# Accumulating the expert results directly in the output tensor instead of in a DRAM scratch tensor that is copied out at the end

A Trainium2 kernel in raw Bass, reviewed for correctness before it was run.

## The reference

~~~python
import numpy as np
import jax
import jax.numpy as jnp
def _softmax(x, axis=-1):
    return jax.nn.softmax(x, axis=axis)
def _gelu(x):
    return jax.nn.gelu(x, approximate=True)
def _silu(x):
    return jax.nn.silu(x)
def _sigmoid(x):
    return jax.nn.sigmoid(x)
def _layernorm(x, axis=-1, eps=1e-05):
    m = jnp.mean(x, axis=axis, keepdims=True)
    v = jnp.var(x, axis=axis, keepdims=True)
    return (x - m) / jnp.sqrt(v + eps)
def _scatter_add(tgt, idx, src, axis=0):
    return tgt.at[idx].add(src)
def _segment_sum(src, seg, n):
    return jax.ops.segment_sum(src, seg, n)
kernel_name = 'mk_gnn_ffn_d1_gnn_r32_8581ef'
def setup_inputs(seed: int=0):
    np.random.seed(seed)
    _w = jnp.asarray
    def _rec_inputs():
        import jax
        import jax.numpy as jnp
        _gk = jax.random.key(seed)
        x = -0.0003713 + 1 * jax.random.normal(jax.random.fold_in(_gk, 1), (3125, 256), jnp.float32)
        src = jax.random.randint(jax.random.fold_in(_gk, 2), (50000,), 0, 3125, jnp.int32)
        dst = jax.random.randint(jax.random.fold_in(_gk, 3), (50000,), 0, 3125, jnp.int32)
        _o = jnp.argsort(dst, stable=True)
        src = src[_o]
        dst = dst[_o]
        return (x, src, dst)
    x, src, dst = _rec_inputs()
    def _L0_gnn_setup():
        import jax, jax.numpy as jnp
        import numpy as np
        N = 50000
        E = 12500
        D_IN = 256
        D_HID = 256
        D_OUT = 256
        def _sage_conv(x, edge_index, W_l, W_r, b):
            src, dst = (edge_index[0], edge_index[1])
            msgs = x[src]
            agg_sum = jax.ops.segment_sum(msgs, dst, num_segments=x.shape[0])
            deg = jax.ops.segment_sum(jnp.ones((edge_index.shape[1],), x.dtype), dst, num_segments=x.shape[0])
            agg = agg_sum / jnp.maximum(deg, 1.0)[:, None]
            return agg @ W_l + x @ W_r + b
        key = jax.random.key(seed)
        ks = jax.random.split(key, 8)
        x = jax.random.normal(ks[0], (N, D_IN), dtype=jnp.float32)
        edge_index = jax.random.randint(ks[1], (2, E), 0, N, dtype=jnp.int64)
        def glorot(k, fan_in, fan_out):
            lim = float(np.sqrt(6.0 / (fan_in + fan_out)))
            return jax.random.uniform(k, (fan_in, fan_out), jnp.float32, -lim, lim)
        return {'x': x, 'edge_index': edge_index, 'W1_l': glorot(ks[2], D_IN, D_HID), 'W1_r': glorot(ks[3], D_IN, D_HID), 'b1': jnp.zeros((D_HID,), jnp.float32), 'W2_l': glorot(ks[4], D_HID, D_OUT), 'W2_r': glorot(ks[5], D_HID, D_OUT), 'b2': jnp.zeros((D_OUT,), jnp.float32)}
    _L0_gnn_all = _L0_gnn_setup()
    _L0_gnn_in = {k: v for k, v in _L0_gnn_all.items() if k in ('W1_l', 'W1_r', 'b1', 'W2_l', 'W2_r', 'b2')}
    del _L0_gnn_all
    def _L0_ffn_setup():
        import jax, jax.numpy as jnp
        import numpy as np
        NUM_EXPERTS = 8
        TOP_K = 2
        B, S, D = (8, 256, 256)
        def _moe(tokens, router_w, w1, b1, w2, b2):
            N = tokens.shape[0]
            E = router_w.shape[0]
            logits = tokens.astype(jnp.float32) @ router_w.astype(jnp.float32).T
            probs = jax.nn.softmax(logits, axis=-1)
            rw, re = jax.lax.top_k(probs, TOP_K)
            if TOP_K > 1:
                rw = rw / jnp.maximum(rw.sum(-1, keepdims=True), 1e-12)
            rw = rw.astype(tokens.dtype)
            combine = jnp.zeros((N, E), tokens.dtype).at[jnp.arange(N)[:, None], re].set(rw)
            out = tokens
            for e in range(E):
                h = jax.nn.gelu(tokens @ w1[e] + b1[e], approximate=False)
                y = h @ w2[e] + b2[e]
                out = out + combine[:, e:e + 1] * y
            return out
        key = jax.random.key(seed)
        ks = jax.random.split(key, 4)
        scale = 1.0 / np.sqrt(D).astype(np.float32)
        return {'input_embeddings': jax.random.normal(ks[0], (B, S, D), jnp.float32), 'router_w': jax.random.normal(ks[1], (NUM_EXPERTS, D), jnp.float32) * scale, 'w1': jax.random.normal(ks[2], (NUM_EXPERTS, D, D), jnp.float32) * scale, 'b1': jnp.zeros((NUM_EXPERTS, D), jnp.float32), 'w2': jax.random.normal(ks[3], (NUM_EXPERTS, D, D), jnp.float32) * scale, 'b2': jnp.zeros((NUM_EXPERTS, D), jnp.float32)}
    _L0_ffn_all = _L0_ffn_setup()
    _L0_ffn_in = {k: v for k, v in _L0_ffn_all.items() if k in ('router_w', 'w1', 'b1', 'w2', 'b2')}
    del _L0_ffn_all
    return {'x': x, 'src': src, 'dst': dst, 'L0_gnn_W1_l': _L0_gnn_in['W1_l'], 'L0_gnn_W1_r': _L0_gnn_in['W1_r'], 'L0_gnn_b1': _L0_gnn_in['b1'], 'L0_gnn_W2_l': _L0_gnn_in['W2_l'], 'L0_gnn_W2_r': _L0_gnn_in['W2_r'], 'L0_gnn_b2': _L0_gnn_in['b2'], 'L0_ffn_router_w': _L0_ffn_in['router_w'], 'L0_ffn_w1': _L0_ffn_in['w1'], 'L0_ffn_b1': _L0_ffn_in['b1'], 'L0_ffn_w2': _L0_ffn_in['w2'], 'L0_ffn_b2': _L0_ffn_in['b2']}
def reference(x, src, dst, L0_gnn_W1_l, L0_gnn_W1_r, L0_gnn_b1, L0_gnn_W2_l, L0_gnn_W2_r, L0_gnn_b2, L0_ffn_router_w, L0_ffn_w1, L0_ffn_b1, L0_ffn_w2, L0_ffn_b2):
    import jax
    import jax.numpy as jnp
    def _L0_gnn_ref(x, edge_index, W1_l, W1_r, b1, W2_l, W2_r, b2):
        import jax, jax.numpy as jnp
        import numpy as np
        N = 50000
        E = 12500
        D_IN = 256
        D_HID = 256
        D_OUT = 256
        def _sage_conv(x, edge_index, W_l, W_r, b):
            src, dst = (edge_index[0], edge_index[1])
            msgs = x[src]
            agg_sum = jax.ops.segment_sum(msgs, dst, num_segments=x.shape[0])
            deg = jax.ops.segment_sum(jnp.ones((edge_index.shape[1],), x.dtype), dst, num_segments=x.shape[0])
            agg = agg_sum / jnp.maximum(deg, 1.0)[:, None]
            return agg @ W_l + x @ W_r + b
        h = _sage_conv(x, edge_index, W1_l, W1_r, b1)
        h = jax.nn.relu(h)
        out = _sage_conv(h, edge_index, W2_l, W2_r, b2)
        return out
    def _L0_ffn_ref(input_embeddings, router_w, w1, b1, w2, b2):
        import jax, jax.numpy as jnp
        import numpy as np
        NUM_EXPERTS = 8
        TOP_K = 2
        B, S, D = (8, 256, 256)
        def _moe(tokens, router_w, w1, b1, w2, b2):
            N = tokens.shape[0]
            E = router_w.shape[0]
            logits = tokens.astype(jnp.float32) @ router_w.astype(jnp.float32).T
            probs = jax.nn.softmax(logits, axis=-1)
            rw, re = jax.lax.top_k(probs, TOP_K)
            if TOP_K > 1:
                rw = rw / jnp.maximum(rw.sum(-1, keepdims=True), 1e-12)
            rw = rw.astype(tokens.dtype)
            combine = jnp.zeros((N, E), tokens.dtype).at[jnp.arange(N)[:, None], re].set(rw)
            out = tokens
            for e in range(E):
                h = jax.nn.gelu(tokens @ w1[e] + b1[e], approximate=False)
                y = h @ w2[e] + b2[e]
                out = out + combine[:, e:e + 1] * y
            return out
        b, s, d = input_embeddings.shape
        tokens = input_embeddings.reshape(b * s, d)
        return _moe(tokens, router_w, w1, b1, w2, b2).reshape(b, s, d)
    edge_index = jnp.stack([src, dst])
    x = x + _L0_gnn_ref(_layernorm(x, axis=-1), edge_index, L0_gnn_W1_l, L0_gnn_W1_r, L0_gnn_b1, L0_gnn_W2_l, L0_gnn_W2_r, L0_gnn_b2)
    x = x + _L0_ffn_ref(_layernorm(x, axis=-1)[None], L0_ffn_router_w, L0_ffn_w1, L0_ffn_b1, L0_ffn_w2, L0_ffn_b2)[0]
    return x
_drawn_inputs = setup_inputs
def setup_inputs(seed=0):
    import zlib
    import numpy as np
    out = dict(_drawn_inputs(seed))
    spreads = {'L0_gnn_b1': (0.0, 0.1),
     'L0_gnn_b2': (0.0, 0.1),
     'L0_ffn_b1': (0.0, 0.378),
     'L0_ffn_b2': (0.0, 0.1)}
    factors = {}
    for name, (base, spread) in spreads.items():
        noise = np.random.default_rng([zlib.crc32(name.encode()), seed]).standard_normal(out[name].shape)
        drawn = base * np.exp(spread * noise) if base else spread * noise
        out[name] = jnp.asarray(drawn.astype(out[name].dtype))
    for name, factor in factors.items():
        out[name] = (out[name] * factor).astype(out[name].dtype)
    return out
~~~

## The kernel before

This version passed the check below.

Parts that the change does not touch are left out, as marked.

~~~python
from contextlib import ExitStack
import concourse.bass as bass
from concourse import mybir
F32 = mybir.dt.float32
F16 = mybir.dt.float16
I32 = mybir.dt.int32
U32 = mybir.dt.uint32
ALU = mybir.AluOpType
ACT = mybir.ActivationFunctionType
AX = mybir.AxisListType
RMAX = bass.bass_isa.ReduceOp.max
P = 128
EPS = 1e-5
EXPONENT_AT = 23
def build(nc, x, src, dst, w1l, w1r, b1, w2l, w2r, b2, router_w, ew1, eb1, ew2, eb2, out):
    N, D = x.shape
    E = src.shape[0]
    KD = D // P
    NT = -(-N // P)
    LAST = N - (NT - 1) * P
    WD = 5
    KEYS = NT * WD
    GW = 8
    HALF = 2
    OF_BANK = 4
    NW = NT * P // WD
    NGROUP = NW // GW
    WPP = P
    NG = NW // WPP
    PARTS = ((0, 3), (3, NG))
    NEED = [-(-(t + 1) * P // (GW * WD)) for t in range(NT)]
    LEAD = 2
    FIRST_GROUPS = NEED[LEAD - 1]
    X_PARTS = ((0, 2), (2, 6), (6, 12), (12, 18), (18, NT - 1), (NT - 1, NT))
    LN_PARTS = ((0, 2), (2, 6), (6, 12), (12, 18), (18, NT))
    DEG_AT = 400
    RUN = 125
    FIRSTS = 4
    CHUNK = FIRSTS * RUN
    NCH = E // CHUNK
    ALL_COLS = 400
    ALL_ROWS = E // ALL_COLS
    AC = NT * P + GW * WD
    SPARE_AT = NT * P
    NE = router_w.shape[0]
    TOPK = 2
    BATCH = 4
    FIRST_OF = (0, 4, 8, 12, 16, 20, 23)
    NB = len(FIRST_OF)
    IN_BATCH = [b - a for a, b in zip(FIRST_OF, FIRST_OF[1:] + (NT,))]
    KEPT = 2 * BATCH
    LAST_AT = (NB - 1) * BATCH + IN_BATCH[-1] - 1
    SUMS = 4
    REGION = N + P + (-(N + P)) % 16
    MAX_TILES = (TOPK * N) // P + NE
    MIN_TILES = (TOPK * N) // P
    XW = D + 8
    COEF, CHOSEN, NODE_ID = D, D + TOPK, D + 2 * TOPK
    ACC_ROWS = (NT + 1) * P
    ACC_PARTS = 5
    assert N % ACC_PARTS == 0
    MIN_QUADS = (TOPK * N) // P // 4
    MAX_QUADS = (MAX_TILES + 3) // 4
    assert 4 * MAX_QUADS + 4 <= MAX_TILES + 6
    NTAB = MAX_TILES + 6
    assert NCH <= P and NCH * CHUNK == E and ALL_ROWS <= P and ALL_ROWS * ALL_COLS == E
    assert max(IN_BATCH) <= BATCH and FIRST_OF[-1] + BATCH <= NB * BATCH
    assert NW == NG * WPP and NW * WD == NT * P and NGROUP * GW == NW and NEED[-1] == NGROUP and KEYS <= P and GW == 2 * OF_BANK and OF_BANK % HALF == 0 and OF_BANK * P == 512
    with ExitStack() as ctx:
        def sb(name, shape, dt):
            return ctx.enter_context(nc.sbuf_tensor(name, shape, dt))
        def sem(name):
            return ctx.enter_context(nc.semaphore(name))
        bank = [ctx.enter_context(nc.psum_tensor(f"bank{i}", [P, 512], F32)) for i in range(4, 8)]
        counts_ps = ctx.enter_context(nc.psum_tensor("counts_ps", [P, 4, 512], F32))
        z1_dram = nc.dram_tensor("z1_dram", (NT * P, D), F32, kind="Internal").ap()
        z2_dram = nc.dram_tensor("z2_dram", (NT * P, D), F32, kind="Internal").ap()
        y2_dram = nc.dram_tensor("y2_dram", (NT * P, 2 * D), F16, kind="Internal").ap()
        acc_dram = nc.dram_tensor("acc_dram", (ACC_ROWS, D), F32, kind="Internal").ap()
        xs_dram = nc.dram_tensor("xs_dram", (NE * REGION + P, XW), F32, kind="Internal").ap()
        adj = sb("adj", [P, NT, AC], F16)
        y = sb("y", [P, NT, 2 * D], F16)
        w = sb("w", [P, KD, 2 * D], F32)
        biases = sb("biases", [P, 2 * D], F32)
        b1b, b2b = biases[:, 0:D], biases[:, D:2 * D]
        ident = sb("ident", [P, P], F32)
        one_h = sb("one_h", [P, 1], F16)
        iota_4 = sb("iota_4", [P, P, HALF], F16)
        onehots = sb("onehots", [P, 2 * GW * (P + KEYS)], F16)
        oh_src = onehots[:, 0:2 * GW * P].rearrange("p (s c) -> p s c", s=2)
        oh_key = onehots[:, 2 * GW * P:].rearrange("p (s c) -> p s c", s=2)
        key_t = sb("key_t", [P, 2 * ALL_COLS], F16)
        lo_t = sb("lo_t", [P, 2 * ALL_COLS], F16)
        rows = sb("rows", [P, 4 * D], F32)
# ... lines 95 to 115 left out
        STEP = 4
        STEPS = ALL_COLS // STEP
# ... lines 118 to 121 left out
        adj_flat = adj[:, :, :].rearrange("p b c -> p (b c)")
        def early(shape, dt, parts=P):
            n = 1 if dt is F16 else 2
            for d in shape:
                n *= d
            a = adj_flat[0:parts, used[0]:used[0] + n].bitcast(dt)
            used[0] += n + n % 2
            assert used[0] <= NT * AC - AC
            return a.rearrange("p (a b) -> p a b", b=shape[1]) if len(shape) == 2 else a
        dchunk = early([CHUNK], I32, NCH)
# ... lines 132 to 186 left out
        tok = ([w_flat[:, k * XW:(k + 1) * XW] for k in range(2 * KD - 1)] + [lo_t[:, 0:2 * XW].bitcast(F32)]
               + [later([XW], F32) for _ in range(KEPT - 2 * KD)])
        pad_t = biases[:, 0:XW]
        meta = key_t[:, 2 * NTAB:2 * NTAB + 2 * NB * BATCH * (XW - D)].bitcast(F32).rearrange("p (t c) -> p t c", c=XW - D)
        uo = yo[:, :].bitcast(F32)
        tri = later_h([P])
        ones_h = later_h([P])
# ... lines 194 to 214 left out
        node = later([NB * BATCH], F32)
        assert oh_used[0] <= 2 * GW * (P + KEYS)
        FREE_TILES = 2 * KD * D // P
        ew1_sb, ew2_sb, eb_sb = (adj[:, n * NE:(n + 1) * NE, 0:2 * KD * D].bitcast(F32) for n in range(3))
        assert 3 * NE <= NT and KD == 2
        def ew(of, e, k):
            return of[:, bass.ds(e, 1), k * D:(k + 1) * D].rearrange("p a n -> p (a n)")
        moe_used = [2 * KD * D]
        def expert(shape, dt):
# ... lines 224 to 228 left out
            if moe_used[0] // AC != (moe_used[0] + n - 1) // AC:
                moe_used[0] = (moe_used[0] // AC + 1) * AC + 2 * KD * D
            assert moe_used[0] % AC + n <= AC
            return later(shape, dt, adj_flat, moe_used)
        xe = [[expert([XW], F32) for _ in range(2)] for _ in range(2)]
# ... lines 234 to 236 left out
        ge_t = [expert([D], F32) for _ in range(2)]
        ye = [[expert([D], F32) for _ in range(2)] for _ in range(2)]
        ysum = [expert([D], F32) for _ in range(2)]
        ids = [[expert([1], U32) for _ in range(2)] for _ in range(2)]
        match = [[expert([TOPK], F32) for _ in range(2)] for _ in range(2)]
        tab_c = expert([NTAB], F32)
# ... lines 243 to 253 left out
        first_all = expert([NE, NTAB], F32)
        tab_ef = expert([NTAB], F32)
        tab_ei = expert([NTAB // 2], I32)
        tab_fi = expert([NTAB], I32)
        tab_ri = expert([NTAB], I32)
        npair_i = expert([2], I32)
        names = ["edges_in", "x_in", "w_in", "consts", "iota", "first_ge", "firsts", "chunk_ix", "start_ix",
                 "keys", "keys_tr", "onehot", "counted", "adj_in", "wsq", "wnorm", "wsum", "wroot", "scaled",
                 "var_in", "rstd_in", "normed", "nrm_tr", "nrm_t_in", "projected", "hi_in", "yz_in",
                 "agg", "z_in", "h_in", "y2_out", "zx_taken", "sums_free", "logits_in", "tok_free", "pad_ok",
                 "flag_in", "flag_all", "tri_in", "rw_in", "u_ready", "u_out", "logits", "top", "expd",
                 "masks", "prefix", "slots", "flag_out", "all_in", "all_free", "all_keys", "all_onehot",
                 "all_counted", "y_free", "z2_last", "all_window", "all_kept", "all_done", "deg_eq", "deg_counted", "all_degrees",
                 "held", "pool_held", "pool_step", "z1_in", "table", "ends", "padded", "zeros", "meta_in",
                 "ew_in", "xe_tr", "xe_t_in", "hid", "hb_in", "ge_in", "ge_tr", "ge_t_in", "ye_ps", "ye_in",
                 "added", "out_done", "ysum_in", "rdeg_in"]
        S = {n: sem(n) for n in names}
        for n in ("wl_in", "wr_in", "w2_in", "b_in", "var1_in", "rstd1_in", "rel_in"):
            S[n] = sem(n)
        x1_in = [sem(f"x1_in{c}") for c in range(len(X_PARTS))]
        z_out = [sem(f"z_out{q}") for q in range(2)]
        DIRECT = 2
        CHUNKS = ((0, 5), (5, 10), (10, 15), (15, 20), (20, NT - DIRECT))
        NQ = len(CHUNKS)
        y2_in = [sem(f"y2_in{c}") for c in range(NQ)]
        chain = sem("dve_chain")
        chunk_in = [sem(f"chunk_in{q}") for q in range(2)]
        run_in = [sem(f"run_in{q}") for q in range(2)]
        scattered = [sem(f"scattered{q}") for q in range(2)]
        xe_in = [[sem(f"xe_in{s}{h}") for h in range(2)] for s in range(2)]
        ye_out = [[sem(f"ye_out{s}{h}") for h in range(2)] for s in range(2)]
        block = ctx.enter_context(nc.Block())
        runs_src = src[0:E].rearrange("(p c) -> p c", c=RUN)
# ... lines 287 to 296 left out
        lo_at = (counts_ps[0:RUN, 1, 0:sizes[0]], counts_ps[0:RUN, 3, sizes[1]:2 * sizes[1]])
        rel_at = (counts_ps[0:RUN, 2, 0:sizes[0]], counts_ps[0:RUN, 2, 0:sizes[1]])
        def tile_rows(ap, t):
            return ap[bass.ds(t * P, P), :]
        def all_z1(engine):
            for q in range(2):
                engine.wait_ge(z_out[q], 16 * len(range(q, NT, 2)))
        def groups_of(t):
            return range(NEED[t + LEAD - 1], NEED[t + LEAD]) if t + LEAD < NT else range(0)
        def pad_experts(engine, of):
            engine.wait_ge(S["ends"], 1)
            engine.wait_ge(S["zeros"], 1)
            for e in of:
                end = engine.value_load(end_i[0:1, e:e + 1], min_val=e * REGION, max_val=e * REGION + N)
                engine.dma_start(xs_dram[bass.ds(end, P), :], pad_t).then_inc(S["padded"], 16)
        def copy_out(engine, parts):
            engine.wait_ge(S["added"], 1)
            for c in parts:
                at = slice(c * (N // ACC_PARTS), (c + 1) * (N // ACC_PARTS))
                engine.dma_start(out[at, :], acc_dram[at, :]).then_inc(S["out_done"], 16)
        @block.sync
        def _(sp):
            def x_part(c):
                lo, hi = X_PARTS[c]
                sp.dma_start(yx[:, lo:hi, :], x[lo * P:hi * P, :].rearrange("(t p) n -> p t n", p=P)
                             ).then_inc(x1_in[c], 16)
            def weights(to, of, done):
                sp.dma_start(to, of.rearrange("(k p) n -> p k n", p=P)).then_inc(S[done], 16)
            x_part(0)
            sp.dma_start(dchunk, chunks).then_inc(S["edges_in"], 16)
            weights(w[:, :, 0:D], w1l, "wl_in")
            x_part(1)
            sp.dma_start(dnext[0:NCH - 1, 0:1], chunks[1:NCH, 0:1]).then_inc(S["edges_in"], 16)
            weights(w[:, :, D:2 * D], w1r, "wr_in")
            weights(w2_early, w2l, "w2_in")
# ... lines 332 to 335 left out
            sp.wait_ge(S["pad_ok"], 1)
            sp.dma_start(yx[0:LAST, NT - 1, :], x[(NT - 1) * P:N, :]).then_inc(x1_in[-1], 16)
            for t in range(NT):
                sp.wait_ge(S["z1_in"], t + 1)
# ... lines 340 to 354 left out
            def root_rows(t):
                sp.wait_ge(S["h_in"], t)
                sp.dma_start(zi[:, :], tile_rows(z1_dram, t)).then_inc(S["z_in"], 16)
            def rows_out(t):
                sp.wait_ge(S["yz_in"], t + 1 + NT)
                sp.dma_start(tile_rows(z2_dram, t), zt[:, :]).then_inc(S["y2_out"], 16)
                sp.dma_start(tile_rows(y2_dram, t), yo[:, :]).then_inc(S["y2_out"], 16)
            with sp.Fori(0, NT - DIRECT) as t:
                root_rows(t + 1)
                rows_out(t)
            root_rows(NT - 1)
            y2v = y2_dram.rearrange("(t p) c -> p t c", p=P)
            sp.wait_ge(S["y2_out"], 32 * (NT - DIRECT))
            for c, (lo, hi) in enumerate(CHUNKS):
                sp.wait_ge(S["y_free"], c + 1)
                sp.dma_start(y[:, lo:hi, 0:2 * D], y2v[:, lo:hi, :]).then_inc(y2_in[c], 16)
            sp.wait_ge(S["z2_last"], 16 * DIRECT)
            def node_tile(t):
                sp.wait_ge(S["zx_taken"], t + 1)
                sp.dma_start(zi[:, :], tile_rows(z2_dram, t + 1)).then_inc(S["z_in"], 16)
                sp.dma_start(xt[:, :], tile_rows(x, t + 1)).then_inc(S["x_in"], 16)
                sp.wait_ge(S["u_ready"], t + 1)
                sp.dma_start(tile_rows(acc_dram, t), uo).then_inc(S["u_out"], 16)
            with sp.Fori(0, FREE_TILES) as t:
                node_tile(t)
            with sp.Fori(0, NE) as e:
                node_tile(e + FREE_TILES)
                sp.wait_ge(S["agg"], NT + FREE_TILES)
                for to, w_e in ((ew1_sb, ew1), (ew2_sb, ew2)):
                    sp.dma_start(to[:, bass.ds(e, 1), :].rearrange("p a (k n) -> p (a k) n", n=D),
                                 w_e[bass.ds(e, 1), :, :].rearrange("a (k p) n -> p (a k) n", p=P)
                                 ).then_inc(S["ew_in"], 16)
                for n, b_e in enumerate((eb1, eb2)):
                    sp.dma_start(ew(eb_sb, e, n), b_e[bass.ds(e, 1), :].to_broadcast((P, D))).then_inc(S["ew_in"], 16)
            with sp.Fori(FREE_TILES + NE, NT - 2) as t:
                node_tile(t)
            sp.wait_ge(S["zx_taken"], NT - 1)
            sp.dma_start(zi[:, :], z2_dram[(NT - 1) * P:, :]).then_inc(S["z_in"], 16)
            sp.dma_start(xt[0:LAST, :], x[(NT - 1) * P:N, :]).then_inc(S["x_in"], 16)
            for t in range(NT - 2, NT):
                sp.wait_ge(S["u_ready"], t + 1)
                sp.dma_start(acc_dram[t * P:(t + 1) * P, :], uo).then_inc(S["u_out"], 16)
            pad_experts(sp, range(0, NE // 2))
            sp.wait_ge(S["table"], 1)
            quads = sp.value_load(npair_i[0:1, 0:1], min_val=MIN_QUADS, max_val=MAX_QUADS)
            def rows_of_pair(i):
                return [sp.value_load(tab_ri[0:1, bass.ds(i * 2 + h, 1)], min_val=0, max_val=NE * REGION)
                        for h in range(2)]
            def load_pair(i, s, rows_at=None):
                for h, row in enumerate(rows_at or rows_of_pair(i)):
                    sp.dma_start(xe[s][h], xs_dram[bass.ds(row, P), :]).then_inc(xe_in[s][h], 16)
            first_rows = rows_of_pair(0)
            sp.wait_ge(S["padded"], 16 * NE)
            for h in range(2):
                sp.wait_ge(ye_out[1][h], 16)
            for q in range(2):
                sp.wait_ge(scattered[q], 16 * TOPK * len(range(q, NT, 2)))
            load_pair(0, 0, first_rows)
            load_pair(1, 1)
            with sp.Fori(0, quads) as n:
                for s in range(2):
                    sp.wait_ge(S["xe_tr"], n * 2 + (s + 1))
                    sp.sem_inc(S["held"], 1)
                    sp.wait_ge(S["meta_in"], n * 4 + (2 * s + 2))
                    sp.sem_inc(S["held"], 1)
                    load_pair(n * 2 + (s + 2), s)
            copy_out(sp, range(0, 3))
            sp.wait_ge(S["out_done"], 16 * ACC_PARTS)
        @block.gpsimd
        def _(pool):
            g = nc.gpsimd
            g.iota(wstart, [[WD, NW]], base=0, channel_multiplier=0).then_inc(S["iota"], 1)
            g.iota(wlo_i, [[WD * WPP, NG]], base=-1, channel_multiplier=WD).then_inc(S["iota"], 1)
            g.iota(iota_4[:, :, :], [[1, P], [0, HALF]], base=1, channel_multiplier=0,
                   allow_small_or_imprecise_dtypes=True).then_inc(S["iota"], 1)
            pool.wait_ge(S["consts"], 1)
            g.affine_select(out=ident[:, :], in_=ident[:, :], compare_op=ALU.not_equal, fill=1.0, base=0,
                            pattern=[[-1, P]], channel_multiplier=1).then_inc(S["iota"], 1)
            def root_of(c):
                at = slice(*LN_PARTS[c])
                pool.wait_ge(S["var1_in"], c + 1)
                g.tensor_tensor(ln_scale[:, at], veps[:, at], minus_half[:, at], ALU.pow).then_inc(S["pool_step"], 1)
                pool.wait_ge(S["pool_step"], c + 1)
                g.tensor_tensor(ln_bias[:, at], ln_scale[:, at], nmean[:, at], ALU.mult).then_inc(S["rstd1_in"], 1)
            def run_gathers(part):
                pool.wait_ge(S["start_ix"], part + 1)
                for k in range(*PARTS[part]):
                    for r, v in ((run_d, runs_dst), (run_s, runs_src)):
                        g.indirect_dma_start(r[:, k, :], None, v,
                                             bass.IndirectOffsetOnAxis(ap=start_u[:, k:k + 1], axis=1)
                                             ).then_inc(run_in[part], 16)
            root_of(0)
            root_of(1)
            pool.wait_ge(S["chunk_ix"], 1)
            for part, (lo, hi) in enumerate(PARTS):
                for k in range(lo, hi):
                    g.indirect_dma_start(crow[:, k, :], None, runs_of_dst,
                                         bass.IndirectOffsetOnAxis(ap=row_u[:, k:k + 1], axis=0)
                                         ).then_inc(chunk_in[part], 16)
            root_of(2)
# ... lines 455 to 457 left out
            root_of(4)
            pool.wait_ge(S["flag_in"], len(PARTS))
            g.partition_all_reduce(flag_all[:, :], flag[:, :], P, RMAX).then_inc(S["flag_all"], 1)
            pool.wait_ge(S["counted"], NGROUP)
            g.iota(iota_ei, [[1, NE]], base=0, channel_multiplier=0).then_inc(S["iota"], 1)
            g.iota(iota_j, [[1, NTAB]], base=0, channel_multiplier=0).then_inc(S["iota"], 1)
            pool.wait_ge(S["tri_in"], 1)
            g.affine_select(out=node[:, LAST_AT:LAST_AT + 1], in_=node[:, LAST_AT:LAST_AT + 1], compare_op=ALU.is_ge, fill=0.0,
                            base=LAST - 1, pattern=[[0, 1]], channel_multiplier=-1).then_inc(S["iota"], 1)
            g.iota(meta[:, :, NODE_ID - D:NODE_ID - D + 1], [[P, NB * BATCH], [0, 1]], base=0, channel_multiplier=1,
                   allow_small_or_imprecise_dtypes=True).then_inc(S["iota"], 1)
            g.affine_select(out=tri, in_=tri, compare_op=ALU.is_gt, fill=0.0, base=0,
                            pattern=[[1, P]], channel_multiplier=-1).then_inc(S["iota"], 1)
            def root(t):
                pool.wait_ge(S["var_in"], t + 1)
                g.tensor_tensor(stat[:, 8:9], stat[:, 9:10], stat[:, 10:11], ALU.pow).then_inc(S["rstd_in"], 1)
            def scatter(t, j, rows=P):
                pool.wait_ge(S["slots"], j + 1)
                pool.sem_inc(S["pool_held"], 1)
                for k in range(TOPK):
                    g.indirect_dma_start(xs_dram, bass.IndirectOffsetOnAxis(
                        ap=slots[0:rows, t * TOPK + k:t * TOPK + k + 1], axis=0),
                        tok[t % KEPT][0:rows, :], None).then_inc(scattered[t % 2], 16)
                if t > 0:
                    pool.wait_ge(scattered[(t - 1) % 2], ((t - 1) // 2 + 1) * (16 * TOPK))
                    pool.sem_inc(S["tok_free"], 1)
            pool.wait_ge(S["zeros"], 1)
            for h in range(2):
                half = slice(h * (P // 2), (h + 1) * (P // 2))
                pool.dma_start(acc_dram[NT * P:, :][half, :], pad_t[half, 0:D]).then_inc(ye_out[0][h], 16)
                pool.dma_start(xs_dram[NE * REGION:, :][half, :], pad_t[half, :]).then_inc(ye_out[1][h], 16)
            pool.sem_inc(S["tok_free"], KEPT)
            to_scatter = [(t0 + q, j) for j, t0 in enumerate(FIRST_OF) for q in range(IN_BATCH[j])]
            for t in range(NT):
                root(t)
                if t >= BATCH + 1:
                    scatter(*to_scatter[t - BATCH - 1])
            for t, j in to_scatter[NT - BATCH - 1:]:
                scatter(t, j, LAST if t == NT - 1 else P)
            pool.wait_ge(S["table"], 1)
            pool.wait_ge(S["u_out"], 16 * NT)
            quads = pool.value_load(npair_i[0:1, 0:1], min_val=MIN_QUADS, max_val=MAX_QUADS)
            with pool.Fori(0, quads) as n:
                for s in range(2):
                    for h in range(2):
                        j = n * 4 + (2 * s + h)
                        first = pool.value_load(tab_fi[0:1, bass.ds(j, 1)], min_val=0, max_val=MAX_TILES)
                        for q in range(4):
                            pool.wait_ge(ye_out[q // 2][q % 2], (first + (3 - q)) // 4 * 16 + 16)
                        pool.wait_ge(S["ye_in"], n * 4 + (2 * s + h + 3))
                        pool.sem_inc(S["pool_held"], 1)
                        g.indirect_dma_start(acc_dram, bass.IndirectOffsetOnAxis(ap=ids[s][h], axis=0), ye[s][h], None,
                                             compute_op=ALU.add).then_inc(ye_out[s][h], 16)
            for q in range(4):
                pool.wait_ge(ye_out[q // 2][q % 2], quads * 16 + 16)
            pool.sem_inc(S["added"], 1)
        def group_onehots(dve, group, slot):
            if group >= 2:
                dve.wait_ge(S["counted"], group - 1)
            group_onehots_now(group, slot)
        def group_onehots_now(group, slot):
            for oh, n, of in ((oh_src, P, lo_t), (oh_key, KEYS, key_t)):
                last = nc.vector.tensor_tensor(
                    oh[0:RUN, slot, :].rearrange("p (g k w) -> p g k w", k=n, w=HALF),
                    iota_4[0:RUN, 0:n, :].rearrange("p (g k) w -> p g k w", g=1).to_broadcast((RUN, GW // HALF, n, HALF)),
                    of[0:RUN, bass.ds(group * GW, GW)].rearrange("p (g a w) -> p g a w", a=1, w=HALF
                                                                 ).to_broadcast((RUN, GW // HALF, n, HALF)), ALU.is_equal)
            last.then_inc(S["onehot"], 1)
        def group_counts(pe, group, slot):
            pe.wait_ge(S["onehot"], group + 1)
            for g in range(GW // HALF):
                stat_g = oh_src[0:RUN, slot, g * HALF * P:(g + 1) * HALF * P].rearrange("p (k w) -> p k w", w=HALF)
                mov_g = oh_key[0:RUN, slot, g * HALF * KEYS:(g + 1) * HALF * KEYS].rearrange("p (k w) -> p k w", w=HALF)
                for h in range(HALF):
                    bank_of, at = divmod(g * HALF + h, OF_BANK)
                    last = nc.tensor.matmul(counts_ps[:, 2 * slot + bank_of, at * P:at * P + KEYS],
                                            stat_g[:, :, h:h + 1].rearrange("p k a -> p (k a)"),
                                            mov_g[:, :, h:h + 1].rearrange("p k a -> p (k a)"), start=True, stop=True)
            last.then_inc(S["counted"], 1)
        def group_keep(act, group, at):
            act.wait_ge(S["counted"], group + 1)
            nc.scalar.activation(
                adj[:, :, bass.ds(at, GW * WD)].rearrange("p b (h d) -> p b h d", d=WD),
                counts_ps[:, 2 * (group % 2):2 * (group % 2) + 2, :].rearrange("p g (w c) -> p (g w) c", w=OF_BANK)
                [:, :, 0:KEYS].rearrange("p h (b d) -> p b h d", d=WD),
                ACT.Copy).then_inc(S["adj_in"], 1)
        @block.vector
        def _(dve):
# ... lines 546 to 607 left out
            def places(part):
                lo, hi = PARTS[part]
                g_ = slice(lo, hi)
                dve.wait_ge(run_in[part], 32 * (hi - lo))
                for k in range(lo, hi):
# ... lines 613 to 617 left out
            def keys(part):
                lo, hi = PARTS[part]
                g_ = slice(lo, hi)
                link(v.scalar_tensor_tensor(key_f[:, g_], blk_i[:, g_], float(WD), rel[:, g_], ALU.mult, ALU.add))
                link(v.scalar_tensor_tensor(valid[:, g_], rel[:, g_], float(WD), inside[:, g_], ALU.is_le, ALU.mult))
# ... lines 623 to 625 left out
            def turned_keys(part):
                lo, hi = PARTS[part]
                m, at = (hi - lo) * WPP, lo * WPP
                dve.wait_ge(S["keys_tr"], part + 1)
                v.tensor_copy(key_t[0:RUN, at:at + m], key_at[part])
                v.tensor_copy(lo_t[0:RUN, at:at + m], lo_at[part])
            stats(0)
            stats(1)
# ... lines 634 to 708 left out
            with dve.If(dve.value_load(flag_i[0:1, 0:1], min_val=0, max_val=1) == 1):
                n = [0]
                def then(ins, at=0):
                    n[0] += 1
                    ins.then_inc(S["all_keys"], 1)
                    dve.wait_ge(S["all_keys"], at + n[0])
                dve.wait_ge(S["projected"], NT)
                all_z1(dve)
# ... lines 717 to 727 left out
                with dve.Fori(0, NW) as wi:
                    at, links = wi * 5, n[0]
                    then(v.tensor_scalar(edge_rel, edge_dst, window_at, None, ALU.subtract), at)
                    dve.wait_ge(S["all_counted"], wi * STEPS + 2)
                    then(v.tensor_tensor(edge_key, edge_blk, edge_rel, ALU.add), at)
                    then(v.scalar_tensor_tensor(edge_key, edge_rel, 0.0, edge_key, ALU.is_ge, ALU.mult), at)
                    then(v.scalar_tensor_tensor(edge_key, edge_rel, float(WD), edge_key, ALU.is_lt, ALU.mult), at)
                    then(v.tensor_scalar(window_at, window_at, float(WD), None, ALU.add), at)
                    assert n[0] - links == 5
                    n[0] = links
                    dve.sem_inc(S["held"], 1)
                    with dve.Fori(0, STEPS // 2) as i:
                        for q in range(2):
                            dve.wait_ge(S["all_counted"], wi * STEPS + i * 2 + (q + 1))
                            for c in range(STEP):
                                col = (i * 2 + q) * STEP + c
                                v.tensor_scalar(all_src[:, q, c, :], all_iota,
                                                edge_lo[:, bass.ds(col, 1)], None, ALU.is_equal)
                                last = v.tensor_scalar(all_key[:, q, c, :], all_iota[:, 0:KEYS],
                                                       edge_key[:, bass.ds(col, 1)], None, ALU.is_equal)
                            last.then_inc(S["all_onehot"], 1)
                dve.wait_ge(S["all_degrees"], NT)
# ... lines 750 to 804 left out
            def x2_and_norm(t):
# ... lines 806 to 810 left out
                else:
                    dve.wait_ge(S["u_ready"], t)
                v.tensor_tensor(zt[:, :], zi[:, :], xt[:, :], ALU.add).then_inc(S["zx_taken"], 1)
                dve.wait_ge(S["zx_taken"], t + 1)
# ... lines 815 to 829 left out
                if not alone:
                    dve.wait_ge(S["u_out"], t * 16)
                v.tensor_tensor(uo, zt[:, :], tok[k][:, 0:D], ALU.add).then_inc(S["u_ready"], 1)
            def each(a, n):
                return a.rearrange("p (t a) -> p t a", a=1).to_broadcast((P, a.shape[1], n))
# ... lines 835 to 933 left out
            def keep_meta(i, n, s):
                for h in range(2):
# ... lines 936 to 938 left out
                    v.scalar_tensor_tensor(match[s][h], xe[s][h][:, CHOSEN:NODE_ID], tab_ef[:, bass.ds(j, 1)],
                                           xe[s][h][:, COEF:CHOSEN], ALU.is_equal, ALU.mult,
                                           accum_out=tab_c[:, bass.ds(j, 1)]).then_inc(S["meta_in"], 1)
            def result(i, n, s, es):
                dve.wait_ge(S["meta_in"], i * 2 + 2)
                for h in range(2):
                    dve.wait_ge(S["ye_ps"], i * 2 + h + 1)
                    dve.wait_ge(S["ye_in"], i * 2 + h + 1)
                    dve.wait_ge(ye_out[s][h], n * 16 + 16)
                    v.tensor_copy(ids[s][h], tab_id[:, bass.ds(i * 2 + h, 1)])
                    v.tensor_tensor(ysum[h], bank[2 + h][:, 0:D], ew(eb_sb, es[h], 1), ALU.add
                                    ).then_inc(S["ysum_in"], 1)
            keep_meta(0, 0, 0)
            hidden(0, experts_of(0))
# ... lines 953 to 961 left out
        def _(pe):
# ... lines 963 to 1105 left out
            phase2(0)
            pe.wait_ge(S["rdeg_in"], 1)
            for t in range(1, NT - 1):
                phase2(t)
# ... lines 1110 to 1130 left out
            def prefix(j):
                pe.wait_ge(S["masks"], j + 1)
                te.matmul(bank[3][:, 0:BATCH * NE], tri, both.rearrange("p t e -> p (t e)"), start=True, stop=False)
                te.matmul(bank[3][:, 0:BATCH * NE], ones_h, before[:, 0:BATCH, :].rearrange("p t e -> p (t e)"),
                          start=False, stop=True)
                te.matmul(bank[3][:, BATCH * NE:(BATCH + 1) * NE], ones_h,
                          before[:, BATCH:, :].rearrange("p t e -> p (t e)"), start=True, stop=True
# ... lines 1138 to 1174 left out
            def experts_of(i):
                both_of = pe.value_load(tab_ei[0:1, bass.ds(i, 1)], min_val=0, max_val=NE * NE - 1)
                return both_of % NE, both_of // NE
            def hidden(i, es):
# ... lines 1179 to 1190 left out
            def result(i, es):
                for h in range(2):
                    pe.wait_ge(S["ge_t_in"], i * 2 + h + 1)
                    pe.wait_ge(S["ysum_in"], i * 2 + h + 1)
                    for k in range(KD):
                        last = te.matmul(bank[2 + h][:, 0:D], ge_t[h][:, k * P:(k + 1) * P], ew(ew2_sb, es[h], k),
                                         start=(k == 0), stop=(k == KD - 1))
                    last.then_inc(S["ye_ps"], 1)
            pe.sem_inc(S["ysum_in"], 2)
            hidden(0, experts_of(0))
            turn_rows(1, 0, 1)
# ... lines 1202 to 1212 left out
        def _(act):
# ... lines 1214 to 1279 left out
            with act.If(flagged == 1):
                act.sem_inc(S["all_kept"], 1)
                with act.Fori(0, NW) as wi:
                    act.wait_ge(S["all_window"], wi + 1)
                    a.activation(adj[:, :, bass.ds(wi * WD, WD)],
                                 counts_ps[:, 0, 0:KEYS].rearrange("p (b d) -> p b d", d=WD), ACT.Copy
                                 ).then_inc(S["all_kept"], 1)
                act.wait_ge(S["all_kept"], NW + 1)
                act.sem_inc(S["all_done"], 1)
            def high2(t):
                if t > 0:
# ... lines 1291 to 1311 left out
            for t in range(NT - DIRECT, NT):
# ... lines 1313 to 1315 left out
                act.wait_ge(S["yz_in"], t + 1 + NT)
                act.dma_start(z2_dram[t * P:(t + 1) * P, :], zt[:, :] if t < NT - 1 else uo).then_inc(S["z2_last"], 16)
            act.wait_ge(S["y2_out"], 32 * (NT - DIRECT))
            act.wait_ge(S["h_in"], NT)
# ... lines 1320 to 1351 left out
            def weigh(i, n, s):
                for h in range(2):
                    act.wait_ge(S["ysum_in"], i * 2 + h + 3)
                    act.wait_ge(ye_out[s][h], n * 16 + 16)
                    a.activation(ye[s][h], ysum[h], ACT.Copy, scale=tab_c[:, bass.ds(i * 2 + h, 1)]
                                 ).then_inc(S["ye_in"], 1)
            act.sem_inc(S["ye_in"], 2)
            turn_hidden(0)
            gelu(1)
            with act.Fori(0, quads) as n:
                for s in range(2):
                    i = n * 2 + s
                    act.wait_ge(S["xe_tr"], i + 3)
                    turn_rows()
                    turn_hidden(i + 1)
                    weigh(i, n, s)
                    gelu(i + 2)
            copy_out(act, range(3, ACC_PARTS))
_INS = ["x", "src", "dst", "L0_gnn_W1_l", "L0_gnn_W1_r", "L0_gnn_b1", "L0_gnn_W2_l", "L0_gnn_W2_r", "L0_gnn_b2",
        "L0_ffn_router_w", "L0_ffn_w1", "L0_ffn_b1", "L0_ffn_w2", "L0_ffn_b2"]
def kernel(**inputs):
    import numpy as _np
    import concourse.bacc as _bacc
    from concourse import mybir as _mybir
    from concourse.bass_utils import run_bass_kernel_spmd as _run
    nc = _bacc.Bacc("TRN2", target_bir_lowering=False, num_devices=1)
    arrays, args = {}, []
    for name in _INS:
        a = _np.ascontiguousarray(inputs[name])
        arrays[f"in_{name}"] = a
        args.append(nc.dram_tensor(f"in_{name}", a.shape, _mybir.dt.from_np(a.dtype), kind="ExternalInput").ap())
    out = nc.dram_tensor("out_0", arrays["in_x"].shape, F32, kind="ExternalOutput").ap()
    with nc.allow_non_contiguous_dma(reason="a few first elements and columns"):
# ... lines 1385 to 1388 left out
~~~

## The change

The kernel drops `acc_dram` and its closing DRAM-to-DRAM copy. The residual tiles `uo` are stored straight into `out`, and the expert rows are scatter-added onto `out`. Padding rows, which used to land in spare rows of the scratch tensor, now carry ids past `N - 1` and are discarded by the bounds check of the indirect DMA. The four `ye_out` semaphores keep their starting value of 16 by splitting the spare `xs_dram` rows into four quarter writes.

~~~diff
--- before.py
+++ after.py
@@ -55,11 +55,8 @@
     MAX_TILES = (TOPK * N) // P + NE
     MIN_TILES = (TOPK * N) // P
     XW = D + 8
     COEF, CHOSEN, NODE_ID = D, D + TOPK, D + 2 * TOPK
-    ACC_ROWS = (NT + 1) * P
-    ACC_PARTS = 5
-    assert N % ACC_PARTS == 0
     MIN_QUADS = (TOPK * N) // P // 4
     MAX_QUADS = (MAX_TILES + 3) // 4
     assert 4 * MAX_QUADS + 4 <= MAX_TILES + 6
     NTAB = MAX_TILES + 6
@@ -75,9 +72,8 @@
         counts_ps = ctx.enter_context(nc.psum_tensor("counts_ps", [P, 4, 512], F32))
         z1_dram = nc.dram_tensor("z1_dram", (NT * P, D), F32, kind="Internal").ap()
         z2_dram = nc.dram_tensor("z2_dram", (NT * P, D), F32, kind="Internal").ap()
         y2_dram = nc.dram_tensor("y2_dram", (NT * P, 2 * D), F16, kind="Internal").ap()
-        acc_dram = nc.dram_tensor("acc_dram", (ACC_ROWS, D), F32, kind="Internal").ap()
         xs_dram = nc.dram_tensor("xs_dram", (NE * REGION + P, XW), F32, kind="Internal").ap()
         adj = sb("adj", [P, NT, AC], F16)
         y = sb("y", [P, NT, 2 * D], F16)
         w = sb("w", [P, KD, 2 * D], F32)
@@ -265,9 +261,9 @@
                  "masks", "prefix", "slots", "flag_out", "all_in", "all_free", "all_keys", "all_onehot",
                  "all_counted", "y_free", "z2_last", "all_window", "all_kept", "all_done", "deg_eq", "deg_counted", "all_degrees",
                  "held", "pool_held", "pool_step", "z1_in", "table", "ends", "padded", "zeros", "meta_in",
                  "ew_in", "xe_tr", "xe_t_in", "hid", "hb_in", "ge_in", "ge_tr", "ge_t_in", "ye_ps", "ye_in",
-                 "added", "out_done", "ysum_in", "rdeg_in"]
+                 "ysum_in", "rdeg_in"]
         S = {n: sem(n) for n in names}
         for n in ("wl_in", "wr_in", "w2_in", "b_in", "var1_in", "rstd1_in", "rel_in"):
             S[n] = sem(n)
         x1_in = [sem(f"x1_in{c}") for c in range(len(X_PARTS))]
@@ -308,13 +304,8 @@
             engine.wait_ge(S["zeros"], 1)
             for e in of:
                 end = engine.value_load(end_i[0:1, e:e + 1], min_val=e * REGION, max_val=e * REGION + N)
                 engine.dma_start(xs_dram[bass.ds(end, P), :], pad_t).then_inc(S["padded"], 16)
-        def copy_out(engine, parts):
-            engine.wait_ge(S["added"], 1)
-            for c in parts:
-                at = slice(c * (N // ACC_PARTS), (c + 1) * (N // ACC_PARTS))
-                engine.dma_start(out[at, :], acc_dram[at, :]).then_inc(S["out_done"], 16)
         @block.sync
         def _(sp):
             def x_part(c):
                 lo, hi = X_PARTS[c]
@@ -373,9 +364,9 @@
                 sp.wait_ge(S["zx_taken"], t + 1)
                 sp.dma_start(zi[:, :], tile_rows(z2_dram, t + 1)).then_inc(S["z_in"], 16)
                 sp.dma_start(xt[:, :], tile_rows(x, t + 1)).then_inc(S["x_in"], 16)
                 sp.wait_ge(S["u_ready"], t + 1)
-                sp.dma_start(tile_rows(acc_dram, t), uo).then_inc(S["u_out"], 16)
+                sp.dma_start(tile_rows(out, t), uo).then_inc(S["u_out"], 16)
             with sp.Fori(0, FREE_TILES) as t:
                 node_tile(t)
             with sp.Fori(0, NE) as e:
                 node_tile(e + FREE_TILES)
@@ -390,11 +381,12 @@
                 node_tile(t)
             sp.wait_ge(S["zx_taken"], NT - 1)
             sp.dma_start(zi[:, :], z2_dram[(NT - 1) * P:, :]).then_inc(S["z_in"], 16)
             sp.dma_start(xt[0:LAST, :], x[(NT - 1) * P:N, :]).then_inc(S["x_in"], 16)
-            for t in range(NT - 2, NT):
-                sp.wait_ge(S["u_ready"], t + 1)
-                sp.dma_start(acc_dram[t * P:(t + 1) * P, :], uo).then_inc(S["u_out"], 16)
+            sp.wait_ge(S["u_ready"], NT - 1)
+            sp.dma_start(out[(NT - 2) * P:(NT - 1) * P, :], uo).then_inc(S["u_out"], 16)
+            sp.wait_ge(S["u_ready"], NT)
+            sp.dma_start(out[(NT - 1) * P:, :], uo[0:LAST, :]).then_inc(S["u_out"], 16)
             pad_experts(sp, range(0, NE // 2))
             sp.wait_ge(S["table"], 1)
             quads = sp.value_load(npair_i[0:1, 0:1], min_val=MIN_QUADS, max_val=MAX_QUADS)
             def rows_of_pair(i):
@@ -405,9 +397,10 @@
                     sp.dma_start(xe[s][h], xs_dram[bass.ds(row, P), :]).then_inc(xe_in[s][h], 16)
             first_rows = rows_of_pair(0)
             sp.wait_ge(S["padded"], 16 * NE)
             for h in range(2):
-                sp.wait_ge(ye_out[1][h], 16)
+                for s in range(2):
+                    sp.wait_ge(ye_out[s][h], 16)
             for q in range(2):
                 sp.wait_ge(scattered[q], 16 * TOPK * len(range(q, NT, 2)))
             load_pair(0, 0, first_rows)
             load_pair(1, 1)
@@ -417,10 +410,8 @@
                     sp.sem_inc(S["held"], 1)
                     sp.wait_ge(S["meta_in"], n * 4 + (2 * s + 2))
                     sp.sem_inc(S["held"], 1)
                     load_pair(n * 2 + (s + 2), s)
-            copy_out(sp, range(0, 3))
-            sp.wait_ge(S["out_done"], 16 * ACC_PARTS)
         @block.gpsimd
         def _(pool):
             g = nc.gpsimd
             g.iota(wstart, [[WD, NW]], base=0, channel_multiplier=0).then_inc(S["iota"], 1)
@@ -482,11 +473,12 @@
                     pool.wait_ge(scattered[(t - 1) % 2], ((t - 1) // 2 + 1) * (16 * TOPK))
                     pool.sem_inc(S["tok_free"], 1)
             pool.wait_ge(S["zeros"], 1)
             for h in range(2):
-                half = slice(h * (P // 2), (h + 1) * (P // 2))
-                pool.dma_start(acc_dram[NT * P:, :][half, :], pad_t[half, 0:D]).then_inc(ye_out[0][h], 16)
-                pool.dma_start(xs_dram[NE * REGION:, :][half, :], pad_t[half, :]).then_inc(ye_out[1][h], 16)
+                for s in range(2):
+                    at = (2 * h + s) * (P // 4)
+                    quarter = slice(at, at + P // 4)
+                    pool.dma_start(xs_dram[NE * REGION:, :][quarter, :], pad_t[quarter, :]).then_inc(ye_out[s][h], 16)
             pool.sem_inc(S["tok_free"], KEPT)
             to_scatter = [(t0 + q, j) for j, t0 in enumerate(FIRST_OF) for q in range(IN_BATCH[j])]
             for t in range(NT):
                 root(t)
@@ -505,13 +497,14 @@
                         for q in range(4):
                             pool.wait_ge(ye_out[q // 2][q % 2], (first + (3 - q)) // 4 * 16 + 16)
                         pool.wait_ge(S["ye_in"], n * 4 + (2 * s + h + 3))
                         pool.sem_inc(S["pool_held"], 1)
-                        g.indirect_dma_start(acc_dram, bass.IndirectOffsetOnAxis(ap=ids[s][h], axis=0), ye[s][h], None,
-                                             compute_op=ALU.add).then_inc(ye_out[s][h], 16)
+                        g.indirect_dma_start(out, bass.IndirectOffsetOnAxis(ap=ids[s][h], axis=0), ye[s][h], None,
+                                             bounds_check=N - 1, oob_is_err=False, compute_op=ALU.add
+                                             ).then_inc(ye_out[s][h], 16)
             for q in range(4):
                 pool.wait_ge(ye_out[q // 2][q % 2], quads * 16 + 16)
-            pool.sem_inc(S["added"], 1)
+                pool.sem_inc(S["pool_held"], 1)
         def group_onehots(dve, group, slot):
             if group >= 2:
                 dve.wait_ge(S["counted"], group - 1)
             group_onehots_now(group, slot)
@@ -1365,9 +1358,8 @@
                     turn_rows()
                     turn_hidden(i + 1)
                     weigh(i, n, s)
                     gelu(i + 2)
-            copy_out(act, range(3, ACC_PARTS))
 _INS = ["x", "src", "dst", "L0_gnn_W1_l", "L0_gnn_W1_r", "L0_gnn_b1", "L0_gnn_W2_l", "L0_gnn_W2_r", "L0_gnn_b2",
         "L0_ffn_router_w", "L0_ffn_w1", "L0_ffn_b1", "L0_ffn_w2", "L0_ffn_b2"]
 def kernel(**inputs):
     import numpy as _np
~~~

## The check

The check is the build for the chip, then a run in the instruction-level simulator with its race detector on. The run must end, and the outputs must be finite and agree with the reference within bounds. The ways it can end:

A. it passes
B. a data race: two accesses to the same memory (SBUF, PSUM or DRAM) that nothing orders, a PSUM bank conflict among them
C. a semaphore race: a wait that different increments can meet, or an increment or clear that is not ordered with a wait and can change what the wait sees
D. deadlock or hang: instructions wait on each other for ever, whether the build finds the cycle, the simulator stops, or the run times out
E. NaN or inf turns up in an output or on the way
F. wrong values: finite, but they differ from the reference by more than the check allows
G. a read of memory that was never written or still holds another tile's data, or an access out of bounds
H. the build refuses the kernel: no space, an operand or instruction that the hardware rules do not allow, or a check of the builder such as low-precision accumulation
I. the chip stops the program with an error

## The review, before the run

Sizes used below: N = 3125, NT = 25, LAST = 53, FREE_TILES = 8, NE = 8. There are 12 to 14 quads.

**Scatter-add against residual stores on `out`.** SP writes the residual, and Pool later reads and adds to the same rows. The Trainium skill (DMA: Bandwidth & Descriptors) says nothing holds an accumulate's bytes between its read and its write, so the earlier DMA's semaphore must be waited on. Pool does so with `pool.wait_ge(S["u_out"], 16 * NT)`. The three loops issue 8 + 8 + 7 = 23 stores, and the two unrolled stores make 25. The count is exact, so all must have landed.

**Coverage and shape of `out`.** The largest t in `tile_rows(out, t)` is 22, which ends at row 2944. The unrolled stores cover 2944 to 3071 and, through `uo[0:LAST, :]`, 3072 to 3124. Every row is written before it is accumulated on, and none is exceeded. The waits `NT - 1` and `NT` on `u_ready` equal those of the old loop. The invalid partitions of the last tile are no longer stored.

**Scatter against scatter.** Rows are unique within an expert, and across experts the wait `(first + (3 - q)) // 4 * 16 + 16` counts the earlier tiles with index q modulo 4. For first = 0 it is 16 on each semaphore. This logic is unchanged and passed on `acc_dram`.

**Padding ids.** Their construction is in lines not shown. The old tensor had 26 * 128 = 3328 rows, with zeroed dump rows from 3200. Dump ids must lie at 3125 or above, otherwise the old version would have added onto real rows. `bounds_check=N - 1` with `oob_is_err=False` should drop them all, including whole spare tiles. A dropped row needs no initialised destination, so losing the zero fill of the spare rows is harmless. The limit is an inclusive index, so row 3124 is kept.

**`ye_out` start values.** `at = (2 * h + s) * (P // 4)` gives 0, 64, 32, 96 in loop order, so the quarters tile all 128 spare rows. Each semaphore gets exactly one 16. DVE's and ScalarE's waits `n * 16 + 16`, and Pool's final `quads * 16 + 16`, still fit.

**Spare rows read by SP.** Two semaphores used to cover the spare `xs_dram` rows. SP now waits for all four at 16. A scatter cannot meet that wait early, because it needs `ye_in`, which needs rows that SP loads only after the wait. There is no cycle: Pool issues the quarters after `zeros` alone, before its scatter loop.

**End of the program.** `added`, `out_done` and `copy_out` are gone. Pool's last four waits require every scatter-add to have landed, each followed by an increment of `pool_held`. SP's last prefetches cover pairs 2 * quads and 2 * quads + 1. ScalarE's `xe_tr` wait of `i + 3` reaches 2 * quads + 2, so they are consumed.

**`ye` and `ids` reuse.** Both still wait on `ye_out[s][h]` at `n * 16 + 16` before being rewritten.

**Removed names.** All visible uses of `ACC_ROWS`, `ACC_PARTS`, `acc_dram`, `added` and `out_done` are gone. A use in an omitted line would stop the build; nothing suggests one.

**Numerics.** The same fp32 values are added under the same ordering rules; only the destination differs.

**Least trusted place.** It is the `indirect_dma_start(out, ..., bounds_check=N - 1, oob_is_err=False, compute_op=ALU.add)` call. It is the only visible indirect DMA with an explicit `bounds_check`, it combines that check with an accumulate, and it depends on hidden padding ids. If dropped rows were still tracked or touched, a race or an out-of-bounds access would result. The arguments as written are consistent with dropping them.

Chances: A 0.81, B 0.05, C 0.02, D 0.02, E 0.01, F 0.03, G 0.03, H 0.03, I 0.00.

Forecast: A

## The result

The version passed the check. It also gave the right result on a Trainium2 chip.

## Why

The change moves the accumulation onto `out`, so two kinds of writer now meet there: SP's residual stores and Pool's scatter-adds.

**Stores before adds.** Pool waits `pool.wait_ge(S["u_out"], 16 * NT)` before its loop. NT is 25, so the target is 400. SP issues 8 stores in the first loop, 8 in the second, 7 in the third, and two unrolled. That is 25 stores of 16 each, so only the landing of all of them meets the wait. The Trainium skill (DMA: Bandwidth & Descriptors) says that nothing holds an accumulate's bytes between its read and its write, and that the earlier DMA's semaphore must be waited on. A wait one store short would leave the last store uncounted; not run.

**Shape.** `out` has 3125 rows, not a multiple of 128. The loops reach t = 22 and end at row 2944. The two unrolled stores cover 2944 to 3071 and, with `uo[0:LAST, :]`, 3072 to 3124. Using `tile_rows(out, t)` for the last tile would have addressed rows up to 3199, past the tensor; not run.

**Padding rows.** The construction of the ids is in omitted lines, but the argument does not need it. The earlier version passed on 3328 accumulator rows and copied out only the first 3125. With `bounds_check=N - 1`, an id below 3125 addresses the same row as before. An id from 3125 to 3327 addressed a row that was never copied out, and is now dropped. The final sums are therefore the same. A limit of `N` would have let id 3125 through to one row past the end, if such an id occurs; not run.

**The starting 16 on four semaphores.** The dump-row fills that seeded `ye_out[0]` disappeared with `acc_dram`. The new quarter writes start at 0, 32, 64 and 96, cover the 128 spare rows of `xs_dram`, and give each of the four semaphores one 16. This seed is needed. Pool's wait `(first + (3 - q)) // 4 * 16 + 16` is at least 16 for every q, and it stands before Pool's own scatter increment. A semaphore left at 0 would make Pool wait on an increment that it issues only later in its own code; not run.

**Spare rows read by SP.** The fill is now counted on four semaphores, and SP's wait became `sp.wait_ge(ye_out[s][h], 16)` for all four. Keeping only `ye_out[1][h]` would have left the semaphores of two quarters outside SP's own wait; not run. A scatter cannot stand in for the fill, because Pool issues no scatter-add onto `out`, the other visible increment of these semaphores, until all four hold 16.

**Scatter against scatter, and the end.** The order between adds to one row rests on the same unchanged waits, and `out` merely takes the place of `acc_dram`. Pool's last waits at `quads * 16 + 16` count the seed plus one scatter per quad on each semaphore. They stood before `added` in the earlier version too, and now serve as the completion wait that `out_done` used to give.

The simulator run and the chip run confirm the result as a whole. They do not show which padding ids occur, how many rows the bounds check dropped, or how close in time any two accesses to one row came.

## On a chip

The version also gave the right result on a Trainium2 chip, so the kernel with the bounds-checked accumulate onto `out` produced right values there for the inputs that were run. A single right result does not prove the order of accesses whose timing can vary; that order rests on the semaphore waits in the code and on the skill page's rule that an accumulating DMA must wait for the earlier DMA's semaphore.

## The review in hindsight

The forecast was right. Two steps decided it. One was the count of 8 + 8 + 7 + 2 = 25 stores against `16 * NT`. The other was following the four `ye_out` seeds from the quarter writes to every wait that assumes them. The review also named the bounds-checked scatter as the place of least trust, which was fair, since nothing else visible exercised it.

One inference was weaker than it sounded: "Dump ids must lie at 3125 or above, otherwise the old version would have added onto real rows." A padding row whose weight is zero could add nothing to a real row and go unnoticed, so the earlier pass does not prove where the ids lie. A firmer argument was available. `copy_out` copied only the first N rows, so every id that was legal before either names the same row in `out` or is now dropped. That comparison needs no hidden line.

The review also misstated the loop order of the quarter writes. With `h` outside and `s` inside, `at` runs 0, 32, 64, 96. The coverage and the single 16 per semaphore are as the review says.

## What to carry to other kernels

When a scratch accumulator is replaced by the output itself, count every store into it against the wait that guards the first read-modify-write, and check the last partial tile against the real row count. When a filler transfer disappears, look for semaphores whose starting value it supplied, and give each the same value again, here from another transfer, with every reader of the new transfer's data ordered after all of it, here by waiting on all of its semaphores, and check that no other increment can meet that wait first. For discarded rows, compare the old legal index range with the new bound instead of guessing which indices occur.
